# A change to a kernel

A Trainium2 kernel in raw Bass. Each change is traced through the code before it is run; then its result is given, and at the end why.

## The inputs

The reference program's inputs, by name, type and shape:

~~~text
x: float32 [4, 512, 128]
ctx_1024: float32 [4, 77, 128]
mask_BxSxS2_ff1: float32 [4, 512, 77]
mask_BxS2_bf0: bool [4, 77]
mask_BxS2_bf1: bool [4, 77]
g_xattn: float32 [4]
g_ffn: float32 [4]
L0_xattn_Wq: float32 [128, 128]
L0_xattn_bq: float32 [128]
L0_xattn_Wk: float32 [128, 128]
L0_xattn_bk: float32 [128]
L0_xattn_Wv: float32 [128, 128]
L0_xattn_bv: float32 [128]
L0_ffn_W_fc: float32 [512, 128]
L0_ffn_ln_w: float32 [512]
L0_ffn_ln_b: float32 [512]
L0_ffn_W_proj: float32 [128, 512]
L1_xattn_Wq: float32 [128, 128]
L1_xattn_bq: float32 [128]
L1_xattn_Wk: float32 [128, 128]
L1_xattn_bk: float32 [128]
L1_xattn_Wv: float32 [128, 128]
L1_xattn_bv: float32 [128]
L1_xattn_Wo: float32 [128, 128]
L1_xattn_bo: float32 [128]
L1_xattn_logit_scale: float32 [16]
L1_xattn_bias_table: float32 [257, 16]
L1_ffn_gate_w: float32 [128, 64]
L1_ffn_gate_b: float32 [64]
L1_ffn_w1: float32 [64, 128, 512]
L1_ffn_b1: float32 [64, 512]
L1_ffn_w2: float32 [64, 512, 128]
L1_ffn_b2: float32 [64, 128]
L2_xattn_ln_x_g: float32 [128]
L2_xattn_ln_x_b: float32 [128]
L2_xattn_ln_l_g: float32 [128]
L2_xattn_ln_l_b: float32 [128]
L2_xattn_qn_g: float32 [64]
L2_xattn_kn_g: float32 [64]
L2_xattn_Wq: float32 [128, 1024]
L2_xattn_Wkv: float32 [128, 2048]
L2_xattn_Wout: float32 [1024, 128]
L2_xattn_bout: float32 [128]
L2_ffn_router_w: float32 [128, 8]
L2_ffn_w1: float32 [8, 128, 352]
L2_ffn_v1: float32 [8, 128, 352]
L2_ffn_w2: float32 [8, 352, 128]
L2_ffn_bias: float32 [128]
L3_xattn_Wq: float32 [128, 128]
L3_xattn_Wk: float32 [128, 128]
L3_xattn_Wv: float32 [128, 128]
L3_xattn_Wo: float32 [128, 128]
L3_xattn_q_norm_w: float32 [8]
L3_xattn_k_norm_w: float32 [8]
L3_ffn_Wg: float32 [16, 128]
L3_ffn_We_gate: float32 [16, 64, 128]
L3_ffn_We_up: float32 [16, 64, 128]
L3_ffn_We_down: float32 [16, 128, 64]
L3_ffn_Ws_gate: float32 [256, 128]
L3_ffn_Ws_up: float32 [256, 128]
L3_ffn_Ws_down: float32 [128, 256]
L3_ffn_Wsg: float32 [1, 128]
~~~

## The kernel

This version passes the check below. Parts that the changes do not touch are left out, as marked.

~~~python
from contextlib import ExitStack, contextmanager
import concourse.bass as bass
import numpy as np
from concourse import mybir
F32 = mybir.dt.float32
BF16 = mybir.dt.bfloat16
I32 = mybir.dt.int32
U32 = mybir.dt.uint32
ALU = mybir.AluOpType
ACT = mybir.ActivationFunctionType
AX = mybir.AxisListType
B, S, D = 4, 512, 128
T = B * S
P = 128
TILES = T // P
QT = S // P
SK = 77
H, DH = 16, 8
QUAD, HQ = 4, 4
ROWS = HQ * SK
CH = 3
CR = -(-ROWS // CH)
# ... lines 23 to 28 left out
class Core:
    def __init__(self, nc, ctx, dram):
        self.nc, self.ctx, self.dram = nc, ctx, dram
        self.phases = []
    def sem(self, name):
        if self.phases:
            self.phases[-1].append(self.nc.alloc_semaphore(name))
            return self.phases[-1][-1]
        return self.ctx.enter_context(self.nc.semaphore(name))
# ... lines 38 to 43 left out
    def keep(self, name, shape, dt=F32):
        return self.ctx.enter_context(self.nc.sbuf_tensor(name, shape, dt))
def load_shared(c):
# ... lines 47 to 62 left out
    loaded, got, x_in = c.sem("shared_loaded"), c.sem("shared_cast"), c.sem("x_loaded")
# ... lines 64 to 89 left out
def layer_norm(c, name, pieces, loads=None, scratch=None, eps=LN_EPS):
# ... lines 91 to 93 left out
    with ExitStack() as ctx, c.phase():
# ... lines 95 to 101 left out
        with nc.Block() as block:
# ... lines 103 to 107 left out
            def _(pe):
                def variance(i):
                    w = pieces[i][2]
                    pe.wait_ge(squared, i + 1)
                    nc.tensor.matmul(var[:, i % 4, :w], c.mean[:, :], sq[:, i % 2, :w],
                                     start=True, stop=True).then_inc(var_ready, 1)
# ... lines 114 to 162 left out
def norm_x(c, name, loads=None, scratch=None):
    layer_norm(c, name, [(c.xT[:, s:s + S], c.xn[:, s:s + S], S) for s in range(0, T, S)], loads, scratch)
class TernaryWeights:
    def __init__(self, c, ctx):
        self.c = c
        self.fc, self.proj = (ctx.enter_context(c.nc.sbuf_tensor(f"f0_W{n}", [P, 512], F32)) for n in "fp")
        self.ln = ctx.enter_context(c.nc.sbuf_tensor("f0_ln", [P, 8], F32))
        self.loaded = c.sem("f0_loaded")
    def load(self, sp):
        for dst, src in ((self.fc, "F0_W1"), (self.proj, "F0_W2"), (self.ln, "F0_ln")):
            sp.dma_start(dst[:, :], self.c.dram[src]).then_inc(self.loaded, 16)
def ternary_ffn(c, name, gate, weights):
# ... lines 175 to 179 left out
    with ExitStack() as ctx, c.phase():
        def sb(n, shape, dt=F32):
            return ctx.enter_context(nc.sbuf_tensor(f"{name}_{n}", shape, dt))
        def ps(n, shape):
            return ctx.enter_context(nc.psum_tensor(f"{name}_{n}", shape, F32))
        def sem(n):
            return c.sem(f"{name}_{n}")
# ... lines 187 to 193 left out
        sp_, sq_, ssum = sb("sp", [P, S]), sb("sqq", [P, S]), sb("ssum", [P, 2, S])
# ... lines 195 to 207 left out
        with nc.Block() as block:
# ... lines 209 to 313 left out
            def _(dve):
                def normal(b):
                    dve.wait_ge(rstd_ready, b + 1)
                    nc.vector.tensor_tensor(c.xn[:, tokens(b)], CY[:, b, :], rstd[:, b % 2, :],
                                            ALU.mult).then_inc(normed, 1)
                def variance(b):
                    dve.wait_ge(mu_sq, b + 1)
                    nc.vector.scalar_tensor_tensor(out=v[:, b, :], in0=MM[:, 1, :], scalar=1.0 / NJ, in1=mu2[:, :],
                                                   op0=ALU.mult, op1=ALU.subtract).then_inc(var_made, 1)
# ... lines 323 to 410 left out
class Router:
    def __init__(self, c, ctx, name, E, weight, bias=None):
        self.c, self.name, self.E, self.weight, self.bias = c, name, E, weight, bias
        self.w = ctx.enter_context(c.nc.sbuf_tensor(name + "_w", [P, E], F32))
        self.bb = ctx.enter_context(c.nc.sbuf_tensor(name + "_bb", [P, E], F32))
        self.loaded = c.sem(name + "_loaded")
    def load(self, sp):
        sp.dma_start(self.w[:, :], self.c.dram[self.weight]).then_inc(self.loaded, 16)
        if self.bias:
            sp.dma_start(self.bb[:, :], self.c.dram[self.bias].partition_broadcast(P)).then_inc(self.loaded, 16)
def route(c, ctx, router, softmax=True):
    nc, name, E, w, bb, loaded = c.nc, router.name, router.E, router.w, router.bb, router.loaded
    top = ctx.enter_context(nc.sbuf_tensor(name + "_top", [P, TILES, 8], F32))
    place = ctx.enter_context(nc.sbuf_tensor(name + "_place", [P, TILES, 8], F32))
    with ExitStack() as own:
# ... lines 426 to 432 left out
        nload = 32 if router.bias else 16
# ... lines 434 to 477 left out
def expert_weights(c, ctx, name, E, top, place, normalise):
    nc = c.nc
    wt = ctx.enter_context(nc.sbuf_tensor(name + "_wt", [P, TILES, P], F32))
    with ExitStack() as own:
# ... lines 482 to 486 left out
        with nc.Block() as block:
            @block.vector
            def _(dve):
# ... lines 490 to 502 left out
                for k in range(2):
                    step(nc.vector.tensor_tensor(hot[:, k, :, :], c.iota[:, 0:E].rearrange("p (a e) -> p a e", a=1)
                                                 .broadcast_to([P, TILES, E]), col(place, k), ALU.is_equal))
# ... lines 506 to 512 stand in the diff
    NTP = 40
    FETCH, SEND, AHEAD, ROUTED = 8, 4, 6, 2
    with ExitStack() as whole, c.phase():
        def sem(n):
            return c.sem(f"{name}_{n}")
# ... lines 518 to 522 left out
        with ExitStack() as ctx:
            def sb(n, shape, dt=F32):
                return ctx.enter_context(nc.sbuf_tensor(f"{name}_{n}", shape, dt))
            W1, V1, W2 = (sb(n, [P, E * FP]) for n in ("W1", "V1", "W2"))
            bias = sb("bias", [P, 2])
            src, dest = sb("src", [P, NTP], U32), sb("dest", [P, NTP], U32)
# ... lines 529 to 533 left out
            def fetch(n):
                nc.gpsimd.indirect_dma_start(
                    out=xs[:, n % FETCH, :], out_offset=None, in_=c.xrows[:, :],
                    in_offset=bass.IndirectOffsetOnAxis(ap=src[:, n:n + 1], axis=0)).then_inc(rows_in[n % FETCH], 16)
            with ExitStack() as own:
                def tmp(n, shape, dt=F32):
                    return own.enter_context(nc.sbuf_tensor(f"{name}_{n}", shape, dt))
# ... lines 541 to 555 left out
                rank, first = tmp("rank", [P, K * TILES]), tmp("first", [P, K * TILES])
# ... lines 557 to 578 left out
                with nc.Block() as block:
                    @block.sync
                    def _(sp):
# ... lines 582 to 585 left out
                        for dst, w in ((W1, "F2_w1"), (V1, "F2_v1")):
                            sp.dma_start(dst[:, :].rearrange("p (e f) -> p e f", e=E)[:, :, 0:F],
# ... lines 588 to 593 stand in the diff
                            pe.wait_ge(squared, b + 1)
                            if b >= 2:
                                pe.wait_ge(logged, b - 1)
                            nc.tensor.matmul(VAR[:, b % 2, :], c.mean[:, :], sq[:, b % 2, :], start=True,
                                             stop=True).then_inc(var_ready, 1)
# ... lines 599 to 612 left out
                        def centre(b):
                            nc.tensor.matmul(CEN[:, b, :], c.center[:, :], c.xT[:, tokens(b)], start=True,
                                             stop=True).then_inc(centred, 1)
# ... lines 616 to 649 left out
                    def _(act):
                        def square(b):
                            act.wait_ge(centred, b + 1)
                            if b >= 2:
                                act.wait_ge(var_ready, b - 1)
                            nc.scalar.activation(sq[:, b % 2, :], CEN[:, b, :], ACT.Square).then_inc(squared, 1)
# ... lines 656 to 690 left out
                    def _(dve):
                        def normal(b):
                            dve.wait_ge(rstd_ready, b + 1)
                            nc.vector.tensor_tensor(c.xn[:, tokens(b)], CEN[:, b, :], rstd[:, b % 2, :],
                                                    ALU.mult).then_inc(normed, 1)
# ... lines 696 to 1021 left out
class SharedWeights:
    def __init__(self, c, ctx):
        self.c = c
        def sb(n, shape):
            return ctx.enter_context(c.nc.sbuf_tensor(f"f3_{n}", shape, F32))
        self.gate, self.up, self.down = (sb(n, [P, 10, P]) for n in ("Wg", "Wu", "Wd"))
        self.router, self.shared = sb("Wr", [P, 16]), sb("wsg", [P, P])
        self.pair = sb("pair", [48, 8, P])
        self.loaded = c.sem("f3_loaded")
    def load(self, sp):
        d = self.c.dram
        for dst, src in ((self.gate[:, :, :], "F3_Wg"), (self.up[:, :, :], "F3_Wu"), (self.down[:, :, :], "F3_Wd"),
                         (self.router[:, :], "F3_router"), (self.shared[:, :], "F3_Wsg")):
            sp.dma_start(dst, d[src]).then_inc(self.loaded, 16)
        for i in range(3):
            sp.dma_start(self.pair[16 * i:16 * i + 16, :, :], d["pair"][0:16, :, :]).then_inc(self.loaded, 16)
def shared_moe(c, name, gate, weights, out):
# ... lines 1039 to 1042 left out
    with ExitStack() as ctx, c.phase():
        def sb(n, shape, dt=F32):
            return ctx.enter_context(nc.sbuf_tensor(f"{name}_{n}", shape, dt))
        def ps(n, shape):
            return ctx.enter_context(nc.psum_tensor(f"{name}_{n}", shape, F32))
        def sem(n):
            return c.sem(f"{name}_{n}")
# ... lines 1050 to 1055 left out
        dif, th, wk = sb("dif", [P, QT]), sb("th", [P, QT]), sb("wk", [P, 2, QT])
# ... lines 1057 to 1077 left out
        with nc.Block() as block:
# ... lines 1079 to 1085 left out
            def _(pe):
                def variance(b):
                    pe.wait_ge(squared, b + 1)
                    if b >= 2:
                        pe.wait_ge(logged, b - 1)
                    nc.tensor.matmul(BP[:, b % 2, :], c.mean[:, :], sq[:, b % 2, :], start=True,
                                     stop=True).then_inc(var_ready, 1)
# ... lines 1093 to 1199 left out
            def _(dve):
                steps = 0
                def normal(b):
                    dve.wait_ge(rstd_ready, b + 1)
                    nc.vector.tensor_tensor(c.xn[:, tokens(b)], GU[:, b, :], rstd[:, b % 2, :],
                                            ALU.mult).then_inc(normed, 1)
# ... lines 1206 to 1304 left out
class ExpertRing:
    EARLY, ROUTED, SLOTS = 8, 12, 16
    PAIRS = 32
    def __init__(self, c, ctx):
        self.slots = [self.buffers(c, ctx, i) for i in range(self.EARLY)]
        self.loaded = [c.sem(f"ring_loaded{i}") for i in range(self.SLOTS)]
        self.w1_dram, self.w2_dram = c.dram["F1_w1"], c.dram["F1_w2"]
    @staticmethod
    def buffers(c, ctx, i):
        return [ctx.enter_context(c.nc.sbuf_tensor(f"ring_w{n}_{i}", [P, 8 * P], F32)) for n in (1, 2)]
    def extend(self, c, ctx, upto):
        self.slots += [self.buffers(c, ctx, i) for i in range(len(self.slots), upto)]
    def load(self, sp, pair):
# ... lines 1318 to 1329 stand in the diff
            .then_inc(c.rows_zeroed, 16)
        for i in range(ring.EARLY):
            ring.load(sp, i)
    return start
def capacity_moe(c, name, gate, ring):
    nc, d = c.nc, c.dram
    E, K, CAP = 64, 3, 64
    PAIRS = ring.PAIRS
    FETCH, SEND, AHEAD, ROUTED = 8, 4, 6, 2
    with ExitStack() as whole, c.phase():
        def sem(n):
            return c.sem(f"{name}_{n}")
# ... lines 1342 to 1344 left out
        with ExitStack() as ctx:
            def sb(n, shape, dt=F32):
                return ctx.enter_context(nc.sbuf_tensor(f"{name}_{n}", shape, dt))
            ring.extend(c, ctx, ring.ROUTED)
            b2, b1 = sb("b2", [P, PAIRS * D]), sb("b1", [P, PAIRS * 8])
            src, dest = sb("src", [P, PAIRS], U32), sb("dest", [P, PAIRS], U32)
# ... lines 1351 to 1353 left out
            def fetch(n):
                nc.gpsimd.indirect_dma_start(
                    out=xs[:, n % FETCH, :], out_offset=None, in_=c.xrows[:, :],
                    in_offset=bass.IndirectOffsetOnAxis(ap=src[:, n:n + 1], axis=0)).then_inc(rows_in[n % FETCH], 16)
            with ExitStack() as own:
                def tmp(n, shape, dt=F32):
                    return own.enter_context(nc.sbuf_tensor(f"{name}_{n}", shape, dt))
# ... lines 1361 to 1392 left out
                with nc.Block() as block:
# ... lines 1394 to 1404 left out
                    def _(pe):
                        def variance(b):
                            pe.wait_ge(squared, b + 1)
                            if b >= 2:
                                pe.wait_ge(logged, b - 1)
                            nc.tensor.matmul(VAR[:, b % 2, :], c.mean[:, :], sq[:, b % 2, :], start=True,
                                             stop=True).then_inc(var_ready, 1)
# ... lines 1412 to 1448 left out
                        def centre(b):
                            nc.tensor.matmul(CEN[:, b, :], c.center[:, :], c.xT[:, tokens(b)], start=True,
                                             stop=True).then_inc(centred, 1)
# ... lines 1452 to 1478 left out
                    def _(act):
                        def square(b):
                            act.wait_ge(centred, b + 1)
                            if b >= 2:
                                act.wait_ge(var_ready, b - 1)
                            nc.scalar.activation(sq[:, b % 2, :], CEN[:, b, :], ACT.Square).then_inc(squared, 1)
# ... lines 1485 to 1520 left out
                    def _(dve):
                        def normal(b):
                            dve.wait_ge(rstd_ready, b + 1)
                            nc.vector.tensor_tensor(c.xn[:, tokens(b)], CEN[:, b, :], rstd[:, b % 2, :],
                                                    ALU.mult).then_inc(normed, 1)
# ... lines 1526 to 1594 left out
                        first = far[:, :, :].rearrange("p k t -> p (k t)")[:, 0:PAIRS]
# ... lines 1596 to 1822 left out
def latent_attention(c, name, gate):
    nc, d = c.nc, c.dram
    NP, HD, NK = 8, 64, 5
    R = B * NP
    with ExitStack() as ctx, c.phase():
        def sb(n, shape, dt=F32):
            return ctx.enter_context(nc.sbuf_tensor(f"{name}_{n}", shape, dt))
        def ps(n, shape):
            return ctx.enter_context(nc.psum_tensor(f"{name}_{n}", shape, F32))
        def sem(n):
            return c.sem(f"{name}_{n}")
        cn = sb("cn", [P, B * SK])
        Wq, Wk, Wv = (sb(n, [P, NP * P]) for n in ("Wq", "Wk", "Wv"))
        Wo = sb("Wo", [P, NP, P])
        vec = sb("vec", [P, 8])
# ... lines 1838 to 1840 left out
        keym = sb("keym", [P, B * SK], I32)
        negQ = sb("negQ", [P, B, SK], BF16)
        rowm = sb("rowm", [P, B], I32)
# ... lines 1844 to 1858 left out
        loaded, vec_in, prep = sem("loaded"), sem("vec_in"), sem("prep")
        loads = [(Wq[:, :], "A2_Wq"), (Wk[:, :], "A2_Wk"), (Wv[:, :], "A2_Wv"), (Wo[:, :, :], "A2_Wo"),
                 (blk[:, :], "blk64"), (rowm[0:SK, :], "rowmask2")]
        nload = 16 * (len(loads) + 1)
# ... lines 1863 to 1872 left out
        TP, SP = ps("TP", [P, 2, S]), ps("SP", [P, 2, S])
        MS = ps("MS", [P, 2, S])
        DEN, O = MS[:, 0, :], MS[:, 1, :]
        QP, KP = (ps(n, [P, S]) for n in ("QP", "KP"))
# ... lines 1877 to 1888 left out
        def half(h):
# ... lines 1890 to 1910 left out
        with nc.Block() as block:
            @block.tensor
            def _(pe):
# ... lines 1914 to 1944 left out
                def maxima(g, u):
# ... lines 1946 to 2033 left out
                for i in range(FIRST_V):
                    if i >= 2:
                        pe.wait_ge(v_copied, i - 1)
                    bank = (QP, KP)[i % 2]
# ... lines 2038 to 2097 left out
            def _(act):
# ... lines 2099 to 2105 left out
                def rms(g):
# ... lines 2107 to 2175 left out
            def _(dve):
# ... lines 2177 to 2201 left out
                def copy_first_values(i):
                    dve.wait_ge(v_ready, i + 1)
                    bank = (QP, KP)[i % 2]
# ... lines 2205 to 2210 left out
                def reduce(g, u):
# ... lines 2212 to 2299 left out
            def _(pool):
                def cast_q(g):
                    pool.wait_ge(q_normed, g + 1)
                    nc.gpsimd.tensor_copy(qnb[:, g % 4, :], qn[:, g % 4, :]).then_inc(q_cast, 1)
# ... lines 2304 to 2330 left out
                for r in range(R):
                    add_chunks(r)
                    if r + 3 < R:
# ... lines 2334 to 2342 stand in the diff
        def ps(n, shape):
            return ctx.enter_context(nc.psum_tensor(f"{name}_{n}", shape, F32))
# ... lines 2345 to 2352 stand in the diff
        kexp = sb("kexp", [P, B, ROWS])
        kexpb = sb("kexpb", [P, B, ROWS], BF16)
        qT = sb("qT", [P, T])
        qb = sb("qb", [P, T], BF16)
        nm = sb("nm", [P, QT, P], BF16)
# ... lines 2358 to 2365 stand in the diff
            maskT = sb("maskT", [P, B * CH, S])
            maskQ = sb("maskQ", [P, B * QT, SK])
            maskQb = sb("maskQb", [P, B * QT, SK], BF16)
        if relbias:
# ... lines 2370 to 2406 stand in the diff
            if adds:
                dst, src = (maskT, d["maskT"]) if mask else (biasT, d["biasT"])
                sp.dma_start(dst[0:EVEN, :, :], src[0:EVEN, :, :]).then_inc(tall_in, 16)
                sp.dma_start(dst[EVEN:CR, :, :], src[EVEN:CR, :, :]).then_inc(tall_in, 16)
        TP, A, OD = ps("TP", [P, QUAD, 512]), ps("A", [P, 2, 512]), ps("OD", [P, 2, 512])
        O, DEN = OD[:, 0, :], OD[:, 1, :]
        turned = A[:, 0, 0:S // 2].bitcast(BF16)
# ... lines 2414 to 2416 left out
        (k_ready, k_sq, k_ms, k_log, k_made, q_ready, q_sq, q_ms, q_log, q_rms, q_parts, q_added, q_made, q_cast,
         v_ready, v_made, consts, exp_scale, kb_made, masked, k_step, k_spread, tall_made) = (sem(n) for n in (
            "k_ready", "k_sq", "k_ms", "k_log", "k_made", "q_ready", "q_sq", "q_ms", "q_log", "q_rms", "q_parts",
            "q_added", "q_made", "q_cast", "v_ready", "v_made", "consts", "exp_scale", "kb_made", "masked", "k_step",
            "k_spread", "tall_made"))
        (s_ready, s_used, nm_turned, negm_ready, t_ready, t_added, p_ready, pv_done, den_log, den_ready, o_copied,
         o_normed, y_ready, up_ready, x_updated) = (sem(n) for n in (
            "s_ready", "s_used", "nm_turned", "negm_ready", "t_ready", "t_added", "p_ready", "pv_done", "den_log",
            "den_ready", "o_copied", "o_normed", "y_ready", "up_ready", "x_updated"))
        NU = 2 * QT
# ... lines 2427 to 2432 stand in the diff
            @block.sync
            def _(sp):
                start_loads(sp)
                if more_loads:
                    more_loads(sp)
            @block.tensor
# ... lines 2439 to 2457 stand in the diff
                    if u == 0 and b:
                        pe.wait_ge(negm_ready, b)
                    for j in range(2):
                        g = 2 * half + j
                        out = bank[:, j, 0:ROWS]
                        if mask:
                            nc.tensor.matmul(out.rearrange("p (h k) -> p h k", h=HQ), c.identb[:, :],
                                             maskQb[:, b * QT + t:b * QT + t + 1, :].broadcast_to([P, HQ, SK]),
# ... lines 2466 to 2479 left out
                def turn(b):
                    pe.wait_ge(s_used, (b + 1) * NU)
# ... lines 2482 to 2516 left out
                def centre(b):
                    nc.tensor.matmul(TP[:, b, :], c.center[:, :], c.xT[:, b * S:(b + 1) * S], start=True,
                                     stop=True).then_inc(centred, 1)
                def variance(b):
                    pe.wait_ge(squared, b + 1)
                    if b >= 2:
                        pe.wait_ge(logged, b - 1)
                    nc.tensor.matmul(OD[:, b % 2, :], c.mean[:, :], sq[:, b % 2, :], start=True,
                                     stop=True).then_inc(var_ready, 1)
                def queries(b):
                    tokens = c.xn[:, b * S:(b + 1) * S]
                    pe.wait_ge(normed, b + 1)
                    nc.tensor.matmul(TP[:, b, :], Wq[:, :], tokens, start=True, stop=True).then_inc(q_ready, 1)
                    if rope:
                        if b < 2:
                            pe.wait_ge(k_made, 2)
                        else:
                            pe.wait_ge(q_parts, 2 * (b - 1))
                        nc.tensor.matmul(A[:, b % 2, :], Wqp[:, :], tokens, start=True, stop=True).then_inc(q_ready, 1)
                def squares(b):
                    pe.wait_ge(q_sq, b + 1)
# ... lines 2538 to 2543 left out
                def own_values(b):
                    if rope:
                        pe.wait_ge(q_parts, 2 * b + 1)
                        pe.wait_ge(q_sq, b + 1)
                    else:
                        pe.wait_ge(q_cast, b + 1)
                    for i in range(CH):
                        mm = nc.tensor.matmul(TP[0:rows_of(i), b, i * P:(i + 1) * P],
                                              c.ctxrep[:, b, i * CR:i * CR + rows_of(i)], Wv[:, :],
                                              start=True, stop=True)
# ... lines 2554 to 2597 stand in the diff
                    b, i = divmod(n, CH)
                    units = UNITS[i] if b + 1 < B else ()
                    scores(n)
                    if wo and i == 1 and b:
                        output(b - 1)
                    if units:
                        maxima(b + 1, units[0])
# ... lines 2605 to 2614 left out
            def _(act):
# ... lines 2616 to 2627 left out
                def denominators(b):
                    act.wait_ge(pv_done, CH * b + CH)
# ... lines 2630 to 2634 left out
                    if b < B - 1:
                        nc.scalar.copy(osb[:, :], O[:, :]).then_inc(o_copied, 1)
                def raise_by(b):
                    act.wait_ge(y_ready if wo else o_normed, b + 1)
                    if b:
                        act.wait_ge(x_updated, b)
                    nc.scalar.activation(up[:, :], DEN[:, :] if wo else on[:, :], ACT.Identity, bias=cv[:, 2:3],
                                         scale=c.gates[:, gate:gate + 1]).then_inc(up_ready, 1)
                def square_x(b):
                    act.wait_ge(centred, b + 1)
                    if b >= 2:
                        act.wait_ge(var_ready, b - 1)
                    nc.scalar.activation(sq[:, b % 2, :], TP[:, b, :], ACT.Square).then_inc(squared, 1)
                def scale_x(b):
# ... lines 2649 to 2651 left out
                    nc.scalar.activation(lnv[:, b % 2, :], OD[:, b % 2, :], ACT.Ln, bias=LN_EPS).then_inc(logged, 1)
                    act.wait_ge(logged, b + 1)
# ... lines 2654 to 2660 stand in the diff
                act.wait_ge(k_ready, 1)
                if rope:
                    def square(b):
                        act.wait_ge(q_ready, 2 * b + 1)
                        if b >= 2:
                            act.wait_ge(q_ms, b - 1)
                        nc.scalar.activation(rsq[:, b % 2, :], TP[:, b, :], ACT.Square).then_inc(q_sq, 1)
                    def rms(b):
                        act.wait_ge(q_ms, b + 1)
                        nc.scalar.activation(rln[:, b % 2, :], OD[:, b % 2, :], ACT.Ln,
                                             bias=DH * 1e-6).then_inc(q_log, 1)
                        act.wait_ge(q_log, b + 1)
                        if b >= 2:
# ... lines 2674 to 2698 stand in the diff
                        act.wait_ge(q_ready, b + 1)
                        nc.scalar.activation(qT[:, b * S:(b + 1) * S], TP[:, b, :], ACT.Identity, bias=cv[:, 1:2],
# ... lines 2701 to 2706 stand in the diff
                    scale_x(1)
                    square_x(3)
# ... lines 2709 to 2717 stand in the diff
                for n in range(N):
                    b, i = divmod(n, CH)
# ... lines 2720 to 2728 left out
            def _(dve):
                def reduce(b, u):
                    t, half = u // 2, u % 2
                    dve.wait_ge(s_ready, b * NU + u + 1)
                    if b and u == 0:
# ... lines 2734 to 2740 stand in the diff
                    nc.vector.tensor_copy(negm[:, b % 2, :], turned).then_inc(negm_ready, 1)
                def add(n, j):
                    if not adds:
                        return
                    b, i = divmod(n, CH)
# ... lines 2746 to 2759 left out
                def normal(b):
                    dve.wait_ge(rstd_ready, b + 1)
                    nc.vector.tensor_tensor(c.xn[:, b * S:(b + 1) * S], TP[:, b, :], rstd[:, b % 2, :],
                                            ALU.mult).then_inc(normed, 1)
                dve.wait_ge(k_in, nfirst)
# ... lines 2765 to 2773 left out
                if relbias:
# ... lines 2775 to 2777 left out
                    nc.vector.tensor_scalar(rowkeep[0:CR, :, 0:CH], rows, -1.0, 1.0, ALU.mult,
                                            ALU.add).then_inc(masked, 1)
                    nc.vector.tensor_scalar(rowkeep[0:CR, :, CH:], rows, NEG, None, ALU.mult).then_inc(masked, 1)
                    nc.vector.tensor_scalar(keep[:, :], keym[:, :], -1.0, 1.0, ALU.mult, ALU.add).then_inc(k_step, 1)
# ... lines 2782 to 2785 left out
                elif rope:
                    dve.wait_ge(k_ready, 2)
                    dve.wait_ge(k_sq, 1)
                    nc.vector.scalar_tensor_tensor(out=on[:, 0:KV], in0=A[:, 0, 0:KV], scalar=vec[:, 4:5],
                                                   in1=kcs[:, 0, :], op0=ALU.mult, op1=ALU.mult).then_inc(k_made, 1)
                    nc.vector.scalar_tensor_tensor(out=up[:, 0:KV], in0=A[:, 1, 0:KV], scalar=vec[:, 5:6],
                                                   in1=kcs[:, 1, :], op0=ALU.mult, op1=ALU.mult).then_inc(k_made, 1)
# ... lines 2793 to 2801 left out
                nc.vector.tensor_tensor(
                    kexp[:, :, :].rearrange("p b (h k) -> p b h k", h=HQ),
                    kT[:, :].rearrange("p (b a k) -> p b a k", b=B, a=1).broadcast_to([P, B, HQ, SK]),
                    c.quadmask[:, :].rearrange("p (b h k) -> p b h k", b=1, k=1).broadcast_to([P, B, HQ, SK]),
                    ALU.mult).then_inc(k_spread, 1)
                dve.wait_ge(k_spread, 1)
                nc.vector.tensor_copy(kexpb[:, :, :], kexp[:, :, :]).then_inc(kb_made, 1)
# ... lines 2809 to 2827 stand in the diff
                        r, n = rows_of(i), j - i
                        nc.vector.tensor_tensor(
                            vexp[0:r, b, i * P:j * P].rearrange("p (i g e) -> p i g e", i=n, g=QUAD),
                            TP[0:r, b, i * P:j * P].rearrange("p (i g e) -> p i g e", i=n, g=QUAD),
                            c.rowmask[0:r, i:j, :].rearrange("p i (g e) -> p i g e", g=1)
                            .broadcast_to([r, n, QUAD, 32]), ALU.mult).then_inc(v_made, 1)
# ... lines 2834 to 2851 stand in the diff
                                            ALU.add).then_inc(tall_made, 1)
                for b in range(B):
                    if wo and bv and b == B - 1:
                        dve.wait_ge(v_ready, B)
                        nc.vector.tensor_tensor(cv[:, 4:5], TP[:, b, 511:512], vec[:, 3:4],
                                                ALU.add).then_inc(consts, 1)
                    spread_values(b)
                    if b < 3:
                        reduce(0, 2 * b + 2)
# ... lines 2861 to 2863 left out
                nc.vector.tensor_tensor(cv[:, 2:3], cv[:, 4:5] if wo and bv else vec[:, 3:4] if wo else vec[:, 2:3],
                                        c.gates[:, gate:gate + 1], ALU.mult).then_inc(consts, 1)
                shift(0)
                if relbias:
                    dve.wait_ge(tall_in, 32)
# ... lines 2869 to 2888 left out
            def _(pool):
                if relbias:
                    for i in range(3):
                        pool.wait_ge(bq_loaded[i], 16)
                        nc.gpsimd.tensor_copy(biasQb[:, i:i + 1, :], biasQ[:, i:i + 1, :]).then_inc(bq_cast, 1)
                if mask:
                    pool.wait_ge(tall_in, 32)
                    for b in range(1, B):
# ... lines 2897 to 2902 stand in the diff
                    nc.gpsimd.tensor_tensor(on[:, :], osb[:, :], rden[:, :], ALU.mult).then_inc(o_normed, 1)
                    pool.wait_ge(up_ready, b + 1)
                    tokens = c.xT[:, b * S:(b + 1) * S]
                    nc.gpsimd.tensor_tensor(tokens, tokens, up[:, :], ALU.add).then_inc(x_updated, 1)
def flamingo_kernel(nc, dram, out):
    with ExitStack() as ctx:
        c = Core(nc, ctx, dram)
# ... lines 2910 to 2926 stand in the diff
    k = {}
# ... lines 2928 to 2932 left out
    row = np.arange(CH * CR)
    rm = ((row[:, None] // SK == np.arange(32)[None] // DH) & (row[:, None] < ROWS)).astype(f)
# ... lines 2935 to 2939 left out
    def rope(n, theta):
        freqs = f(theta) ** (-np.arange(0, DH, 2, dtype=f) / f(DH))
        ang = np.arange(n, dtype=f)[:, None] * freqs[None]
        half = d % DH % (DH // 2)
# ... lines 2944 to 2947 left out
    k["kcs"] = np.stack([np.tile(kc[:, ::-1], (1, B)), np.tile(ks[:, ::-1], (1, B))], 1)
# ... lines 2949 to 2955 left out
def layout(i):
# ... lines 2957 to 2969 left out
    half = DH // 2
# ... lines 2971 to 2984 left out
    mt[:, :ROWS] = np.tile(m.transpose(0, 2, 1), (1, HQ, 1))
# ... lines 2986 to 2994 left out
    rk[:, :ROWS] = np.tile(km, (1, HQ))
# ... lines 2996 to 3036 left out
def kernel(**inputs):
# ... lines 3038 to 3042 left out
    arrays, dram = {}, {}
    for name, a in {**layout(inputs), **shape_constants()}.items():
        a = _np.ascontiguousarray(a)
        arrays[f"in_{name}"] = a
        dram[name] = nc.dram_tensor(f"in_{name}", a.shape, _mybir.dt.from_np(a.dtype), kind="ExternalInput").ap()
# ... lines 3048 to 3051 left out
~~~

## The check

Each version is built for the chip and then run in the instruction-level simulator with its race detector on. The run must end, and the outputs must be finite and agree with the reference within bounds. A version can fail by a data race, a semaphore race, a deadlock, NaN or inf, wrong values, a read of memory that it has not written, or a refusal by the build. The simulator fills memory that was never written with NaN and refuses most reads of bytes that still belong to an earlier tile. The race detector takes semaphore waits and drains, with what follows from them, as order. Queue order serves between TensorE's matmuls and transposes, except in the row-tile case below; on another engine it does not order a compute instruction's write after an earlier compute instruction's read, whatever the distance. It also counts as data races, when nothing orders them, two engines on one PSUM bank and 32-partition quadrant, reads included; two matmuls from different row tiles of one tiling mode into one bank and quadrant; and two Pool instructions in which different Q7 cores both read or both write the same 16 partitions, the cores being counted from each operand's start partition. A wait on an engine's compute instruction covers its earlier compute instructions. Most reads of SBUF or PSUM bytes last written under another tensor's name are refused, padding included.

## Change 1, to the kernel above

~~~diff
--- before.py
+++ after.py
@@ -506,7 +506,7 @@
                     step(nc.vector.tensor_tensor(hot[:, k, :, :], hot[:, k, :, :], col(top, k), ALU.mult))
                 step(nc.vector.tensor_tensor(wt[:, :, 0:E], hot[:, 0, :, :], hot[:, 1, :, :], ALU.add))
     return wt
-def sorted_glu_moe(c, name, gate):
+def sorted_glu_moe(c, name, gate, attention):
     nc, d = c.nc, c.dram
     E, F, FP, K, NJ = 8, 352, 384, 2, 3
     NT = T * K // P + E - 1
@@ -588,6 +588,7 @@
                                          d[w].rearrange("p (e f) -> p e f", e=E)).then_inc(w_loaded, 16)
                         sp.dma_start(W2[:, :].rearrange("p (u f) -> p u f", u=E * NJ), d["F2_w2"])\
                             .then_inc(w_loaded, 16)
+                        attention.load(sp)
                     @block.tensor
                     def _(pe):
                         def variance(b):
@@ -1318,12 +1319,13 @@
         slot = pair % self.SLOTS
         for dst, src in zip(self.slots[slot], (self.w1_dram, self.w2_dram)):
             sp.dma_start(dst[:, :], src[pair, :, :]).then_inc(self.loaded[slot], 16)
-def first_loads(c, ring, ternary):
+def first_loads(c, ring, ternary, attention):
     c.xrows = c.nc.dram_tensor("token_rows", [T, D], F32, kind="Internal").ap()
     c.yrows = c.nc.dram_tensor("expert_rows", [3 * T + 32 * P, D], F32, kind="Internal").ap()
     c.rows_zeroed = c.sem("rows_zeroed")
     def start(sp):
         ternary.load(sp)
+        attention.load(sp)
         sp.dma_start(c.yrows[0:2 * T, :].rearrange("(p q) d -> p (q d)", p=P), c.dram["zeros"])\
             .then_inc(c.rows_zeroed, 16)
         sp.dma_start(c.yrows[2 * T:3 * T, :].rearrange("(p q) d -> p (q d)", p=P), c.dram["zeros"][:, 0:TILES * D])\
@@ -2334,9 +2336,45 @@
                         cast_q(r + 3)
                         cast_k(r + 3)
                 pool.wait_ge(added, 6 * R)
-def quad_attention(c, name, gate, wq, wk, wv, bq=None, bk=None, bv=None, wo=None, bo=None,
-                   mask=False, relbias=False, rope=False, more_loads=None):
+class QuadWeights:
+    def __init__(self, c, ctx, name, wq, wk, wv, wo=None, mask=False, relbias=False, rope=False):
+        nc, d = c.nc, c.dram
+        def sb(n, shape, dt=F32):
+            return ctx.enter_context(nc.sbuf_tensor(f"{name}_{n}", shape, dt))
+        self.name, self.mask, self.relbias, self.rope = name, mask, relbias, rope
+        self.Wq, self.Wk, self.Wv = sb("Wq", [P, P]), sb("Wk", [P, P]), sb("Wv", [P, P])
+        self.Wo = sb("Wo", [P, P]) if wo else None
+        self.vec = sb("vec", [P, 8])
+        self.k_in, self.loaded = c.sem(f"{name}_k_in"), c.sem(f"{name}_loaded")
+        self.first = [(self.Wk[:, :], d[wk]), (self.vec[:, :], d[name + "_vec"])]
+        self.loads = [(self.Wq[:, :], d[wq]), (self.Wv[:, :], d[wv])]
+        if wo:
+            self.loads.append((self.Wo[:, :], d[wo]))
+        if relbias:
+            self.keym, self.rowm = sb("keym", [P, B * SK], I32), sb("rowm", [P, B * CH], I32)
+            self.first += [(self.keym[:, :], d["keymask"].partition_broadcast(P)),
+                           (self.rowm[0:CR, :], d["rowkeymask"])]
+        if rope:
+            self.Wqp, self.Wkp, self.blk8 = sb("Wqp", [P, P]), sb("Wkp", [P, P]), sb("blk8", [P, P])
+            self.qcs, self.kcs = sb("qcs", [P, 2, S]), sb("kcs", [P, 2, B * SK])
+            self.first += [(self.Wkp[:, :], d[wk + "_p"]), (self.blk8[:, :], d["blk8"]), (self.kcs[:, :, :], d["kcs"])]
+            self.loads += [(self.Wqp[:, :], d[wq + "_p"]), (self.qcs[:, :, :], d["qcs"])]
+        self.nfirst, self.nload = 16 * len(self.first), 16 * len(self.loads)
+    def load(self, sp):
+        for dst, src in self.first:
+            sp.dma_start(dst, src).then_inc(self.k_in, 16)
+        for dst, src in self.loads:
+            sp.dma_start(dst, src).then_inc(self.loaded, 16)
+def quad_attention(c, gate, weights, bv=False, start_weights=False, more_loads=None):
     nc, d = c.nc, c.dram
+    name, mask, relbias, rope = weights.name, weights.mask, weights.relbias, weights.rope
+    Wq, Wk, Wv, Wo, vec = weights.Wq, weights.Wk, weights.Wv, weights.Wo, weights.vec
+    k_in, loaded, nfirst, nload = weights.k_in, weights.loaded, weights.nfirst, weights.nload
+    wo = Wo is not None
+    if relbias:
+        keym, rowm = weights.keym, weights.rowm
+    if rope:
+        Wqp, blk8, qcs, kcs, Wkp = weights.Wqp, weights.blk8, weights.qcs, weights.kcs, weights.Wkp
     with ExitStack() as ctx, c.phase():
         def sb(n, shape, dt=F32):
             return ctx.enter_context(nc.sbuf_tensor(f"{name}_{n}", shape, dt))
@@ -2345,8 +2383,6 @@
         def sem(n):
             return c.sem(f"{name}_{n}")
         adds = mask or relbias
-        Wq, Wk, Wv = sb("Wq", [P, P]), sb("Wk", [P, P]), sb("Wv", [P, P])
-        vec = sb("vec", [P, 8])
         cv = sb("cv", [P, 6])
         kT = sb("kT", [P, B * SK])
         vexp = sb("vexp", [P, B, CH * P])
@@ -2358,8 +2394,6 @@
         negm = sb("negm", [P, 2, S], BF16)
         prob = sb("prob", [P, 8, 512])
         lnd, rden, osb, on, up = (sb(n, [P, S]) for n in ("lnd", "rden", "osb", "on", "up"))
-        if wo:
-            Wo = sb("Wo", [P, P])
         if adds:
             added = sb("added", [P, QUAD, 512])
         if mask:
@@ -2370,37 +2404,19 @@
             biasT = sb("biasT", [P, QUAD * CH, S])
             biasQ = sb("biasQ", [P, 3, QUAD * ROWS])
             biasQb = sb("biasQb", [P, 3, QUAD * ROWS], BF16)
-            keym = sb("keym", [P, B * SK], I32)
             negQ = sb("negQ", [P, B, SK], BF16)
             keep = sb("keep", [P, B * SK])
-            rowm = sb("rowm", [P, B * CH], I32)
             rowkeep = sb("rowkeep", [P, B, 2 * CH])
         if rope:
-            Wqp, Wkp = sb("Wqp", [P, P]), sb("Wkp", [P, P])
-            blk8 = sb("blk8", [P, P])
-            qcs = sb("qcs", [P, 2, S])
-            kcs = sb("kcs", [P, 2, B * SK])
             rsq, rln, rr, ra, rb = (sb(n, [P, 2, S]) for n in ("rsq", "rln", "rr", "ra", "rb"))
-        k_in, loaded, tall_in, bq_cast = sem("k_in"), sem("loaded"), sem("tall_in"), sem("bq_cast")
+        tall_in, bq_cast, mask_in = sem("tall_in"), sem("bq_cast"), sem("mask_in")
         bq_loaded = [sem(f"bq_loaded{i}") for i in range(3)]
-        first = [(Wk[:, :], d[wk]), (vec[:, :], d[name + "_vec"])]
-        loads = [(Wq[:, :], d[wq]), (Wv[:, :], d[wv])]
-        if wo:
-            loads.append((Wo[:, :], d[wo]))
-        if mask:
-            loads.append((maskQ[:, :, :], d["maskQ"]))
-        if relbias:
-            first += [(keym[:, :], d["keymask"].partition_broadcast(P)), (rowm[0:CR, :], d["rowkeymask"])]
-        if rope:
-            first += [(Wkp[:, :], d[wk + "_p"]), (blk8[:, :], d["blk8"]), (kcs[:, :, :], d["kcs"])]
-            loads += [(Wqp[:, :], d[wq + "_p"]), (qcs[:, :, :], d["qcs"])]
-        nfirst, nload = 16 * len(first), 16 * len(loads)
         EVEN = CR - CR % 16
         def start_loads(sp):
-            for dst, src in first:
-                sp.dma_start(dst, src).then_inc(k_in, 16)
-            for dst, src in loads:
-                sp.dma_start(dst, src).then_inc(loaded, 16)
+            if start_weights:
+                weights.load(sp)
+            if mask:
+                sp.dma_start(maskQ[:, :, :], d["maskQ"]).then_inc(mask_in, 16)
             if relbias:
                 for i in range(3):
                     sp.dma_start(biasQ[:, i, :], d["biasQ"][:, i, :]).then_inc(bq_loaded[i], 16)
@@ -2427,6 +2443,8 @@
         N = B * CH
         UNITS = ((0, 1, 2), (3, 4, 5), (6, 7))
         KV = B * SK
+        def own_bank(u):
+            return OD if u and u % 2 == 0 else A
         def quarter(g):
             return slice(32 * g, 32 * g + 32)
         with nc.Block() as block:
@@ -2439,19 +2457,21 @@
             def _(pe):
                 def maxima(b, u):
                     t, half = u // 2, u % 2
-                    bank = OD if b == 0 and half else A
+                    bank = own_bank(u) if b == 0 else A
                     if u == 0:
                         pe.wait_ge(q_cast, b + 1)
                         pe.wait_ge(kb_made, 1)
                     if b == 0 and u == 0 and rope:
                         pe.wait_ge(q_parts, 8)
                     if b == 0 and u == 1:
+                        pe.wait_ge(s_used, 1)
+                    if b == 0 and u == 2:
                         pe.wait_ge(logged, B)
                         if rope:
                             pe.wait_ge(q_log, B)
                     if b == 0 and half == 0 and relbias and t < 3:
                         pe.wait_ge(bq_cast, t + 1)
-                    if b == 0 and u >= 2:
+                    if b == 0 and u >= 3:
                         pe.wait_ge(s_used, u - 1)
                     if b:
                         pe.wait_ge(s_used, b * NU + u)
@@ -2554,44 +2574,54 @@
                     if wo and bv and b == B - 1:
                         mm = nc.tensor.matmul(TP[:, b, 511:512], Wo[:, :], vec[:, 2:3], start=True, stop=True)
                     mm.then_inc(v_ready, 1)
-                for b in range(B - 1):
-                    centre(b)
                 pe.wait_ge(k_in, nfirst)
                 nc.tensor.matmul(A[:, 0, 0:KV], Wk[:, :], ctxall, start=True, stop=True).then_inc(k_ready, 1)
                 if rope:
                     nc.tensor.matmul(A[:, 1, 0:KV], Wkp[:, :], ctxall, start=True, stop=True).then_inc(k_ready, 1)
+                centre(0)
+                centre(1)
+                if rope:
                     pe.wait_ge(k_sq, 1)
                     nc.tensor.matmul(TP[:, 3, 0:KV], blk8[:, :], lnd[:, 0:KV], start=True, stop=True).then_inc(k_ms, 1)
-                    variance(0)
+                variance(0)
+                centre(2)
+                variance(1)
+                if rope:
                     pe.wait_ge(k_log, 1)
-                    centre(3)
-                else:
-                    centre(3)
-                    variance(0)
-                variance(1)
+                centre(3)
                 pe.wait_ge(loaded, nload)
-                queries(0)
-                variance(2)
-                queries(1)
-                variance(3)
                 if rope:
-                    queries(2)
+                    queries(0)
+                    variance(2)
+                    queries(1)
+                    variance(3)
                     squares(0)
-                    queries(3)
-                    for b in range(1, B):
+                    squares(1)
+                    for b in range(2, B):
+                        queries(b)
                         squares(b)
                     for b in range(B):
                         own_values(b)
+                    for u in range(NU):
+                        maxima(0, u)
                 else:
+                    queries(0)
+                    variance(2)
+                    if adds:
+                        pe.wait_ge(masked, 1)
+                    maxima(0, 0)
+                    queries(1)
+                    variance(3)
+                    maxima(0, 1)
                     queries(2)
                     own_values(0)
                     queries(3)
-                if adds:
-                    pe.wait_ge(masked, 1)
-                for u in range(NU):
-                    maxima(0, u)
-                    if not rope and u in (2, 4, 6):
-                        own_values(u // 2)
+                    maxima(0, 2)
+                    own_values(1)
+                    for u in range(3, NU):
+                        maxima(0, u)
+                        if u in (4, 6):
+                            own_values(u // 2)
                 turn(0)
                 pe.wait_ge(v_made, 2 * B)
                 for n in range(N):
@@ -2654,7 +2684,6 @@
                     nc.scalar.activation(rstd[:, b % 2, :], lnv[:, b % 2, :], ACT.Exp, scale=-0.5)\
                         .then_inc(rstd_ready, 1)
                 nc.scalar.preload_act_table_set(LOG_EXP)
-                square_x(0)
                 act.wait_ge(k_in, nfirst)
                 if relbias:
                     nc.scalar.activation(cv[:, 3:4], vec[:, 4:5], ACT.Exp).then_inc(exp_scale, 1)
@@ -2674,25 +2703,33 @@
                             act.wait_ge(q_made, b - 1)
                         nc.scalar.activation(rr[:, b % 2, :], rln[:, b % 2, :], ACT.Exp, scale=-0.5).then_inc(q_rms, 1)
                     nc.scalar.activation(lnd[:, 0:KV], A[:, 0, 0:KV], ACT.Square).then_inc(k_sq, 1)
+                    square_x(0)
                     square_x(1)
                     act.wait_ge(k_ms, 1)
                     nc.scalar.activation(rden[:, 0:KV], TP[:, 3, 0:KV], ACT.Ln, bias=1e-6,
                                          scale=1.0 / DH).then_inc(k_log, 1)
-                    scale_x(0)
                     act.wait_ge(k_log, 1)
                     nc.scalar.activation(osb[:, 0:KV], rden[:, 0:KV], ACT.Exp, scale=-0.5).then_inc(k_log, 1)
+                    def cast(b):
+                        act.wait_ge(q_made, b + 1)
+                        nc.scalar.copy(qb[:, b * S:(b + 1) * S], qT[:, b * S:(b + 1) * S]).then_inc(q_cast, 1)
+                    scale_x(0)
                     square_x(2)
                     scale_x(1)
                     square_x(3)
+                    square(0)
                     scale_x(2)
-                    square(0)
+                    square(1)
                     scale_x(3)
-                    square(1)
-                    for b in range(2, B):
-                        rms(b - 2)
-                        square(b)
-                    rms(B - 2)
-                    rms(B - 1)
+                    rms(0)
+                    rms(1)
+                    square(2)
+                    cast(0)
+                    rms(2)
+                    square(3)
+                    rms(3)
+                    for b in range(1, B):
+                        cast(b)
                 else:
                     nc.scalar.activation(kT[:, :], A[:, 0, 0:KV], ACT.Identity, bias=vec[:, 1:2]).then_inc(k_made, 1)
                     def own_queries(b):
@@ -2701,6 +2738,7 @@
                                              scale=cv[:, 0:1]).then_inc(q_made, 1)
                         nc.scalar.activation(qb[:, b * S:(b + 1) * S], TP[:, b, :], ACT.Identity, bias=cv[:, 1:2],
                                              scale=cv[:, 0:1]).then_inc(q_cast, 1)
+                    square_x(0)
                     square_x(1)
                     scale_x(0)
                     square_x(2)
@@ -2709,9 +2747,10 @@
                     act.wait_ge(consts, 3)
                     own_queries(0)
                     scale_x(2)
+                    own_queries(1)
                     scale_x(3)
-                    for b in range(1, B):
-                        own_queries(b)
+                    own_queries(2)
+                    own_queries(3)
                 act.wait_ge(consts, 5 if wo and bv else 4)
                 if relbias:
                     act.wait_ge(masked, 3)
@@ -2734,7 +2773,7 @@
                         dve.wait_ge(nm_turned, b)
                     nc.vector.tensor_reduce(
                         nm[:, t, 64 * half:64 * half + 64].rearrange("p (a x) -> p a x", a=2)[:, :, 0:HQ],
-                        (OD if b == 0 and half else A)[:, :, 0:ROWS].rearrange("p a (h k) -> p a h k", h=HQ),
+                        (A if b else own_bank(u))[:, :, 0:ROWS].rearrange("p a (h k) -> p a h k", h=HQ),
                         AX.X, ALU.max, negate=True).then_inc(s_used, 1)
                 def shift(b):
                     dve.wait_ge(nm_turned, b + 1)
@@ -2809,19 +2848,19 @@
                 def rotate(b):
                     i = b % 2
                     dve.wait_ge(q_ready, 2 * b + 2)
+                    if b >= 2:
+                        dve.wait_ge(q_made, b - 1)
                     nc.vector.scalar_tensor_tensor(out=ra[:, i, :], in0=TP[:, b, :], scalar=vec[:, 6:7],
                                                    in1=qcs[:, 0, :], op0=ALU.mult, op1=ALU.mult).then_inc(q_parts, 1)
                     nc.vector.scalar_tensor_tensor(out=rb[:, i, :], in0=A[:, i, :], scalar=vec[:, 7:8],
                                                    in1=qcs[:, 1, :], op0=ALU.mult, op1=ALU.mult).then_inc(q_parts, 1)
-                    dve.wait_ge(q_parts, 2 * b + 2)
-                    nc.vector.tensor_tensor(ra[:, i, :], ra[:, i, :], rb[:, i, :], ALU.add).then_inc(q_added, 1)
-                    dve.wait_ge(q_added, b + 1)
-                    dve.wait_ge(q_rms, b + 1)
-                    nc.vector.tensor_tensor(qT[:, b * S:(b + 1) * S], ra[:, i, :], rr[:, i, :],
-                                            ALU.mult).then_inc(q_made, 1)
-                def cast(b):
-                    dve.wait_ge(q_made, b + 1)
-                    nc.vector.tensor_copy(qb[:, b * S:(b + 1) * S], qT[:, b * S:(b + 1) * S]).then_inc(q_cast, 1)
+                    if b == 0:
+                        dve.wait_ge(q_parts, 2)
+                        nc.vector.tensor_tensor(ra[:, 0, :], ra[:, 0, :], rb[:, 0, :], ALU.add).then_inc(q_added, 1)
+                        dve.wait_ge(q_added, 1)
+                def own_rotated():
+                    dve.wait_ge(q_rms, 1)
+                    nc.vector.tensor_tensor(qT[:, 0:S], ra[:, 0, :], rr[:, 0, :], ALU.mult).then_inc(q_made, 1)
                 def spread_values(b):
                     dve.wait_ge(v_ready, b + 1)
                     for i, j in ((0, 2), (2, 3)):
@@ -2834,18 +2873,24 @@
                 normal(0)
                 normal(1)
                 if mask:
-                    dve.wait_ge(loaded, nload)
+                    dve.wait_ge(mask_in, 16)
                     nc.vector.tensor_scalar(maskQb[:, :, :], maskQ[:, :, :], 1e4, -1e4, ALU.mult,
                                             ALU.add).then_inc(masked, 1)
-                normal(2)
-                normal(3)
                 if rope:
                     dve.wait_ge(loaded, nload)
-                    for b in range(B):
+                    rotate(0)
+                    normal(2)
+                    own_rotated()
+                    normal(3)
+                    for b in range(1, B):
                         rotate(b)
-                        cast(b)
-                reduce(0, 0)
-                reduce(0, 1)
+                    reduce(0, 0)
+                    reduce(0, 1)
+                else:
+                    reduce(0, 0)
+                    normal(2)
+                    reduce(0, 1)
+                    normal(3)
                 if mask:
                     dve.wait_ge(tall_in, 32)
                     nc.vector.tensor_scalar(maskT[0:CR, 0:CH, :], maskT[0:CR, 0:CH, :], 1e4, -1e4, ALU.mult,
@@ -2897,6 +2942,15 @@
                         pool.wait_ge(tall_made, b)
                         rows = maskT[0:CR, b * CH:(b + 1) * CH, :]
                         nc.gpsimd.tensor_scalar(rows, rows, 1e4, -1e4, ALU.mult, ALU.add).then_inc(tall_made, 1)
+                if rope:
+                    for b in range(1, B):
+                        i = b % 2
+                        pool.wait_ge(q_parts, 2 * b + 2)
+                        nc.gpsimd.tensor_tensor(ra[:, i, :], ra[:, i, :], rb[:, i, :], ALU.add).then_inc(q_added, 1)
+                        pool.wait_ge(q_added, b + 1)
+                        pool.wait_ge(q_rms, b + 1)
+                        nc.gpsimd.tensor_tensor(qT[:, b * S:(b + 1) * S], ra[:, i, :], rr[:, i, :],
+                                                ALU.mult).then_inc(q_made, 1)
                 for b in range(B - 1):
                     pool.wait_ge(den_ready, b + 1)
                     pool.wait_ge(o_copied, b + 1)
@@ -2910,17 +2964,21 @@
         load_shared(c)
         with ExitStack() as until_moe:
             ring = ExpertRing(c, until_moe)
-            ternary = TernaryWeights(c, until_moe)
-            quad_attention(c, "a0", 0, "L0_Wq", "L0_Wk", "L0_Wv", bq=True, bk=True, bv=True, mask=True,
-                           more_loads=first_loads(c, ring, ternary))
-            ternary_ffn(c, "f0", 4, ternary)
-            quad_attention(c, "a1", 1, "L1_Wq", "L1_Wk", "L1_Wv", bq=True, bk=True, bv=True, wo="L1_Wo", bo=True,
-                           relbias=True)
+            with ExitStack() as until_attention:
+                second = QuadWeights(c, until_attention, "a1", "L1_Wq", "L1_Wk", "L1_Wv", wo="L1_Wo", relbias=True)
+                with ExitStack() as until_ternary:
+                    ternary = TernaryWeights(c, until_ternary)
+                    own = QuadWeights(c, until_ternary, "a0", "L0_Wq", "L0_Wk", "L0_Wv", mask=True)
+                    quad_attention(c, 0, own, bv=True, start_weights=True,
+                                   more_loads=first_loads(c, ring, ternary, second))
+                    ternary_ffn(c, "f0", 4, ternary)
+                quad_attention(c, 1, second, bv=True)
             capacity_moe(c, "f1", 5, ring)
         latent_attention(c, "a2", 2)
-        sorted_glu_moe(c, "f2", 6)
+        third = QuadWeights(c, ctx, "a3", "L3_Wq", "L3_Wk", "L3_Wv", wo="L3_Wo", rope=True)
+        sorted_glu_moe(c, "f2", 6, third)
         shared = SharedWeights(c, ctx)
-        quad_attention(c, "a3", 3, "L3_Wq", "L3_Wk", "L3_Wv", wo="L3_Wo", rope=True, more_loads=shared.load)
+        quad_attention(c, 3, third, more_loads=shared.load)
         shared_moe(c, "f3", 7, shared, out)
 def shape_constants():
     f = np.float32
~~~

### Trace

1. Hunks in order.
- `sorted_glu_moe` takes `attention`; its SP block ends with `attention.load(sp)`.
- `first_loads` also issues `attention.load` for a1.
- New `QuadWeights` owns Wq, Wk, Wv, Wo, vec, keym, rowm, Wqp, Wkp, blk8, qcs, kcs, `k_in` and `loaded`, outside the attention phase.
- `maskQ` moves from `loaded` to the new `mask_in`.
- `own_bank(u)` chooses PSUM A or OD for batch 0; new `s_used` and `logged` waits in `maxima`.
- PE order: key matmuls first; centre, variance, queries, squares and maxima are re-interleaved.
- ACT: `square_x(0)` moves later; rope `cast` moves from DVE to ACT; `own_queries(1)` comes earlier.
- DVE: `reduce` uses `own_bank`; `rotate` is split and gains a `q_made` wait; order of `normal` and `reduce` changes.
- Pool: rope add and multiply for b = 1..3 (ra, rb, rr, qT; `q_added`, `q_made`).
- Top level: nested stacks for the lifetimes.

2. Weights and lifetimes. The three QuadWeights are built outside any `c.phase()`, so `c.sem` takes the `ctx` branch and the semaphores live on. Counts: a0 nfirst 32, nload 32; a1 64 and 48; a3 80 and 80; each matches the DMAs of `load`. Each is loaded once: a0 by `start_weights`, a1 in `first_loads`, a3 in f2. `second` lives until `until_attention` closes, after a1. The stacks close in reverse order. DVE waits `mask_in, 16` before reading `maskQ`. Extra space is about 3.3 KiB for a1 and 10 KiB for a3 during f2. The f2 total cannot be formed from the printed lines.

3. Batch-0 banks without rope. `own_bank`: u = 0, 1 give A, 2 OD, 3 A, 4 OD, 5 A, 6 OD, 7 A. PE and DVE use the same function.
- u=0 overwrites the keys in A. It waits `kb_made`, which follows `kT`, the ACT copy out of A; the lines linking them (2765-2801) are left out.
- u=1 waits `s_used, 1`, the reduce of u=0.
- u=2 waits `logged, 4`, so every `Ln` read of OD is finished.
- u=3 waits `s_used, 2` (u=1, A). u=4 waits 3 (u=2, OD). u=7 waits 6 (u=5, A).
Each reuse waits on the previous reader of its bank.

4. Progress without rope. `maxima(0,0)` needs `q_cast` 1 from `own_queries(0)`, which needs only `queries(0)`, and `masked` 1. For mask, `masked` comes after `normal(1)`, which needs `scale_x(1)` and `variance(1)`, both issued earlier. `variance(3)` needs `logged` 2 and `squared` 4, both ahead of `own_queries(0)` on ACT. `queries(2)` needs `normal(2)`, which follows `reduce(0,0)` and `scale_x(2)`. `queries(3)` needs `normal(3)`, which follows `reduce(0,1)`, already fed by `maxima(0,1)`, and `scale_x(3)`, which follows `own_queries(1)`. `own_values(0)` and `(1)` wait `q_cast` 1 and 2. The chain has no cycle. `queries(b)` overwrites TP bank b after `normed` b+1, which descends from `square_x(b)` through variance and `rstd_ready`.

5. Progress with rope. PE `queries(2)` waits `q_parts` 2 and `normed` 3, and DVE gives both: `rotate(0)`, then `normal(2)`. `own_rotated` waits `q_rms` 1; `rms(0)` follows `scale_x(3)` and needs `squares(0)`, issued before `queries(2)`. `queries(3)` waits `normed` 4 and `q_parts` 4, and it stands after `squares(2)`. `squares(2)` needs `square(2)`, which needs `q_ready` 5, given by `queries(2)`. `rms(2)` waits `q_made` 1 and `rms(3)` waits `q_made` 2; Pool b=1 gives the second after `q_parts` 4 and `q_rms` 2. `rotate(3)` waits `q_made` 2. All resolve. The waits inside `squares` (2538-2543) are left out.

6. Two engines now increment `q_added` and `q_made`. Can Pool's first increment overtake DVE's? Pool b=1 waits `q_parts` 4. Those increments come from `rotate(1)`, later on DVE than the add of `rotate(0)` and `own_rotated`, and a wait on an engine's compute instruction covers its earlier compute instructions. So `q_made` 1 is always DVE's. `rotate(2)` overwrites ra/rb slot 0 after `q_made` 1, and `rotate(3)` overwrites slot 1 after Pool's multiply. `rms(b)` rewrites `rr` after `q_made` b−1. Pool's operands are all SBUF and start at partition 0. This part is ordered.

7. TP bank 3 with rope. `centre(3)` overwrites the key mean squares after `k_log, 1`, the `Ln` read. The `blk8` matmul waits `k_sq`. Both ends are covered.

8. TP bank b read by both ACT and DVE. ACT `square(b)` reads `TP[:, b, :]` after `act.wait_ge(q_ready, 2 * b + 1)`. DVE `rotate(b)` reads `in0=TP[:, b, :]` after `dve.wait_ge(q_ready, 2 * b + 2)`. Neither waits on the other, and `rotate` has no `q_sq` wait. The Trainium skill, PSUM — Partial Sum Buffer, states that ScalarE and VectorE reading one bank and quadrant together collide, and the check counts that as a race.

How was it ordered before? ACT ran `square(0)` before `scale_x(3)`, and DVE ran `normal(3)` (wait `rstd_ready` 4) before `rotate(0)`. Later, `rotate(b-1)` waited `q_rms` b, and `rms(b-1)` came after `square(b)` on ACT: `rms(0)` after `square(1)`, `rms(1)` after `square(2)`, `rms(2)` after `square(3)`. Every pair was covered.

9. b=0 in the new order. Before `rotate(0)` DVE has waited on the following:
- `k_in`, `loaded`: DMA.
- `k_ready`, `q_ready` 2: PE, whose waits up to `queries(0)` are `k_in`, `k_sq` 1, `squared` 2, `k_log` 1, `loaded`, `normed` 1 and `k_made` 2.
- `k_sq`, `k_spread`, `rstd_ready` 2.
`rstd_ready` 2 is `scale_x(1)`. The ACT order is `scale_x(1)`, `square_x(3)`, `square(0)`, so `square(0)` lies after everything DVE has observed. The left-out key lines 2793-2801 precede `normal(0)`. A wait there on `square(0)` would be a cycle, since `square(0)` needs `queries(0)`, which needs `normed` 1.

In the other direction, ACT before `square(0)` waits `k_in`, `k_ready` 1, `k_ms` 1, `k_log` 1, `centred`, `var_ready` up to 2, `logged` and `q_ready` 1. A left-out wait in `scale_x(1)` cannot reach `rotate(0)`, which follows `normal(1)` and so `scale_x(1)`. Nothing waits on `q_parts`. The ACT read and the DVE read of TP bank 0, all four quadrants, are unordered, and both start right after `queries(0)`.

10. The remaining b. `rotate(1)` follows `normal(3)` (`rstd_ready` 4, `scale_x(3)`, after `square(1)`), so it is covered. `rotate(2)` has seen `q_rms` 1, `rstd_ready` 4 and `q_ready` 6; `square(2)` comes after `rms(1)` and is not among these, so bank 2 is a second pair. `rotate(3)` waits `q_made` 2, which reaches only `rms(1)`. `q_ready` 8 reaches `square(2)` through `squares(2)`. `square(3)` stays unordered, a third pair.

11. Weighing. The a0 and a1 paths, the semaphore sharing and progress close on printed lines. SBUF space in f2 could refuse the build earlier, but nothing printed shows an overflow. The cross-engine read of TP bank 0 in a3, `square(0)` against `rotate(0)`, lacks an order on every schedule and should be met first, ahead of banks 2 and 3. The forecast is a PSUM bank conflict reported as a data race.

Verdict before the run: it fails with a data race (chance of passing: 7 in 100).

### Result

The version failed with a data race.

~~~text
PsumBankConflict: PSUM bank conflict (core 0): DVE READ(a3_TP) and the earlier Activation READ(a3_TP) both use PSUM bank 0, partitions 0-31, and nothing orders them: the earlier instruction is Activation instruction #1039 and engine DVE is only synchronized with Activation instructions through #1037.
Prior Instruction I-15284 : ACT Activation wait:S[a3_q_ready]>=1 out=[dt.float32@a3_rsq_set:[[1024, 128], [1, 512]]] in=[dt.float32@a3_TP_set:[[2048, 128], [1, 512]], 0, 1, 0] func=ActivationFunctionType.Square  update:S[a3_q_sq]++1
Current Instruction I-15457 : DVE TensorScalarPtr wait:S[a3_q_ready]>=2 out=[dt.float32@a3_ra_set:[[1024, 128], [1, 512]]] in=[dt.float32@a3_TP_set:[[2048, 128], [1, 512]], dt.float32@a3_vec_set+6:[[8, 128], [1, 1]], dt.float32@a3_qcs_set:[[1024, 128], [1, 512]]] op0=AluOpType.mult reverse0=False op1=AluOpType.mult reverse1=False apply_transpose=False is_tensor_scalar_addr=False is_scalar_tensor_tensor=True is_tensor_tensor_scan=False negate_second_output=False  update:S[a3_q_parts]++1
~~~

## Trying a fix

Steps 8 to 10 found this fault. Activation instruction #1039 is `square(0)` (`a3_q_ready` 1). The DVE read waiting for 2 is `rotate(0)`, ordered only through #1037. A `q_sq` wait in `rotate` orders all four banks, covering `rotate(2)` and `rotate(3)` too.

~~~diff
--- before.py
+++ after.py
@@ -2849,4 +2849,5 @@
                     i = b % 2
                     dve.wait_ge(q_ready, 2 * b + 2)
+                    dve.wait_ge(q_sq, b + 1)
                     if b >= 2:
                         dve.wait_ge(q_made, b - 1)
~~~

Each `rotate(b)` now follows the ACT read of its bank. The new wait should close no cycle: `square(2)` needs only `rotate(0)`, `square(3)` needs `normed` 4, from `normal(3)`, ahead of `rotate(1)`, and `rms(3)`, which waits `q_made` 2, comes after `square(3)`. No space is added. The remaining risk is a second fault later in a3 or in left-out waits, which the first report hid. Chance of passing: 83 in 100.

The patched version passed the check.

The run confirms that the `q_sq` wait cures the fault for the check; the patched version was not run on a chip. It gives up DVE reading a TP bank before ACT does. For `rotate(1)`, already ordered by `normal(3)`, it adds no needed order. The forecast's "`square(2)` needs only `rotate(0)`" is false: `queries(2)` also waits `normed` 3, from `normal(2)`. No second place to mend shows in the printed lines.

## Why change 1 failed

The rule comes from the check and from the Trainium skill, "PSUM — Partial Sum Buffer": two engines may not use one bank and quadrant at once, reads included. Before the change `normal(3)` stood ahead of `rotate(0)` and its `rstd_ready` 4 reached past `square(0)`; for the later banks the `q_rms` waits did it.

A chip would be harmed wherever the two reads overlap: the same page reports a collision error and wrong read data for this pairing.

The trace in hindsight. Steps 8 and 9 decided it; their finding holds. The further pairs of step 10, banks 2 and 3, hold by the code, and the patched version closes them with the same wait; no run tested them alone.

Step 4 is false in "needs only `queries(0)`": `own_queries(0)` also stands behind `act.wait_ge(consts, 3)`, whose first increments are left out. Step 1 calls the `logged` wait in `maxima` new, but it only moves from `u == 1` to `u == 2`. Step 9's "Nothing waits on `q_parts`" holds only for ACT's waits before `square(0)`; PE, Pool and DVE wait on it elsewhere.

Steps 3, 4, 5 and 9 rested partly on left-out lines, so step 11's "close on printed lines" claims too much. The patched version's pass settles, for the check, the space doubt of steps 2 and 11, the `kb_made` link of step 3 and progress in steps 4 and 5.

To carry over. When a change reorders work on PE, ACT or DVE, list each PSUM bank and quadrant that two engines both use, reads included, and find what orders the two uses. A shared wait on the producing matmul orders neither read against the other, and the earlier order may have come from an unrelated wait such as `rstd_ready`.
